# Row-maximum pass of both attention layers computed from the high halves QHI and KQHI, with its waits and column order adapted

A Trainium2 kernel in raw Bass, reviewed for correctness before it was run.

## The reference

~~~python
import numpy as np
import jax
import jax.numpy as jnp
def _softmax(x, axis=-1):
    return jax.nn.softmax(x, axis=axis)
def _gelu(x):
    return jax.nn.gelu(x, approximate=True)
def _silu(x):
    return jax.nn.silu(x)
def _sigmoid(x):
    return jax.nn.sigmoid(x)
def _layernorm(x, axis=-1, eps=1e-05):
    m = jnp.mean(x, axis=axis, keepdims=True)
    v = jnp.var(x, axis=axis, keepdims=True)
    return (x - m) / jnp.sqrt(v + eps)
def _scatter_add(tgt, idx, src, axis=0):
    return tgt.at[idx].add(src)
def _segment_sum(src, seg, n):
    return jax.ops.segment_sum(src, seg, n)
kernel_name = 'mk_cond_resid_d2_seqx_r4_38e995'
def setup_inputs(seed: int=0):
    np.random.seed(seed)
    _w = jnp.asarray
    def _rec_inputs():
        import jax
        import jax.numpy as jnp
        _rk = jax.random.key(seed)
        x = 7.22e-05 + 1 * jax.random.normal(jax.random.fold_in(_rk, 1), (16, 256, 512), jnp.float32)
        _lenS = 256 - jax.random.randint(jax.random.fold_in(_rk, 7), (16,), 0, max(1, 256 // 4) + 1, jnp.int32)
        _lenS2 = 256 - jax.random.randint(jax.random.fold_in(_rk, 8), (16,), 0, max(1, 256 // 4) + 1, jnp.int32)
        cond_2048 = jax.random.bernoulli(jax.random.fold_in(_rk, 11), 0.5063, (16, 512)).astype(jnp.float32)
        return (x, cond_2048)
    x, cond_2048 = _rec_inputs()
    def _L0_cond_setup():
        import jax, jax.numpy as jnp
        import numpy as np
        NH = 8
        NEG = -1e+30
        key = jax.random.key(seed)
        k1, k2, k3, k4 = jax.random.split(key, 4)
        B, D, T = (4, 256, 512)
        x = jax.random.normal(k1, (B, D, T), dtype=jnp.float32)
        mask = jax.random.randint(k2, (B, T), 0, 2).astype(jnp.float32)
        lim = float(np.sqrt(6.0 / (D + D)))
        Wq = jax.random.uniform(k3, (D, D), dtype=jnp.float32, minval=-lim, maxval=lim)
        Wo = jax.random.uniform(k4, (D, D), dtype=jnp.float32, minval=-lim, maxval=lim)
        return {'x': x, 'mask': mask, 'Wq': Wq, 'Wo': Wo}
    _L0_cond_all = _L0_cond_setup()
    _L0_cond_in = {k: v for k, v in _L0_cond_all.items() if k in ('Wq', 'Wo')}
    del _L0_cond_all
    def _L1_cond_setup():
        import jax, jax.numpy as jnp
        import numpy as np
        HEADS = 16
        EPS = 1e-06
        def _rms_norm(x, g):
            xf = x.astype(jnp.float32)
            y = xf * jax.lax.rsqrt(jnp.mean(xf * xf, axis=-1, keepdims=True) + EPS)
            return y.astype(x.dtype) * g
        key = jax.random.key(seed)
        ks = jax.random.split(key, 6)
        b, n, dim, emb_dim = (4, 512, 512, 512)
        d_head = dim // HEADS
        return {'x': jax.random.normal(ks[0], (b, n, dim), jnp.float32), 'emb': jax.random.normal(ks[1], (b, 1, emb_dim), jnp.float32), 'W_emb': jax.random.normal(ks[2], (emb_dim, 2 * dim), jnp.float32) * emb_dim ** (-0.5), 'b_emb': jnp.zeros((2 * dim,), jnp.float32), 'g_norm': jnp.ones((dim,), jnp.float32), 'W_qkv': jax.random.normal(ks[3], (dim, 3 * dim), jnp.float32) * dim ** (-0.5), 'g_q': jnp.ones((d_head,), jnp.float32), 'g_k': jnp.ones((d_head,), jnp.float32), 'W_out': jax.random.normal(ks[4], (dim, dim), jnp.float32) * dim ** (-0.5)}
    _L1_cond_all = _L1_cond_setup()
    _L1_cond_in = {k: v for k, v in _L1_cond_all.items() if k in ('W_emb', 'b_emb', 'g_norm', 'W_qkv', 'g_q', 'g_k', 'W_out')}
    del _L1_cond_all
    return {'x': x, 'cond_2048': cond_2048, 'L0_cond_Wq': _L0_cond_in['Wq'], 'L0_cond_Wo': _L0_cond_in['Wo'], 'L1_cond_W_emb': _L1_cond_in['W_emb'], 'L1_cond_b_emb': _L1_cond_in['b_emb'], 'L1_cond_g_norm': _L1_cond_in['g_norm'], 'L1_cond_W_qkv': _L1_cond_in['W_qkv'], 'L1_cond_g_q': _L1_cond_in['g_q'], 'L1_cond_g_k': _L1_cond_in['g_k'], 'L1_cond_W_out': _L1_cond_in['W_out']}
def reference(x, cond_2048, L0_cond_Wq, L0_cond_Wo, L1_cond_W_emb, L1_cond_b_emb, L1_cond_g_norm, L1_cond_W_qkv, L1_cond_g_q, L1_cond_g_k, L1_cond_W_out):
    import jax
    import jax.numpy as jnp
    def _L0_cond_ref(x, mask, Wq, Wo):
        import jax, jax.numpy as jnp
        import numpy as np
        NH = 8
        NEG = -1e+30
        B, D, T = x.shape
        dk = D // NH
        scale = 1.0 / jnp.sqrt(jnp.asarray(dk, x.dtype))
        xt = jnp.transpose(x, (0, 2, 1))
        q = xt @ Wq.T
        qh = q.reshape(B, T, NH, dk).transpose(0, 2, 1, 3)
        scores = scale * jnp.einsum('bhqd,bhkd->bhqk', qh, qh)
        cmask = mask[:, None, None, :]
        rmask = mask[:, None, :, None]
        logits = (scores * cmask + (1.0 - cmask) * NEG) * rmask
        attn = jax.nn.softmax(logits, axis=-1)
        ctx = jnp.einsum('bhqk,bhkd->bhqd', attn, qh)
        ctx = ctx.transpose(0, 2, 1, 3).reshape(B, T, D)
        out = ctx @ Wo.T
        return jnp.transpose(out, (0, 2, 1))
    def _L1_cond_ref(x, emb, W_emb, b_emb, g_norm, W_qkv, g_q, g_k, W_out):
        import jax, jax.numpy as jnp
        import numpy as np
        HEADS = 16
        EPS = 1e-06
        def _rms_norm(x, g):
            xf = x.astype(jnp.float32)
            y = xf * jax.lax.rsqrt(jnp.mean(xf * xf, axis=-1, keepdims=True) + EPS)
            return y.astype(x.dtype) * g
        b, n, dim = x.shape
        h = HEADS
        d = dim // h
        scale_shift = emb @ W_emb + b_emb
        scale, shift = jnp.split(scale_shift, 2, axis=-1)
        xn = _rms_norm(x, g_norm) * (1.0 + scale) + shift
        qkv = xn @ W_qkv
        qkv = qkv.reshape(b, n, 3, h, d)
        q, k, v = jnp.moveaxis(qkv, 2, 0)
        q = jnp.swapaxes(q, 1, 2)
        k = jnp.swapaxes(k, 1, 2)
        v = jnp.swapaxes(v, 1, 2)
        q = _rms_norm(q, g_q)
        k = _rms_norm(k, g_k)
        logits = jnp.einsum('bhqd,bhkd->bhqk', q, k) * d ** (-0.5)
        attn = jax.nn.softmax(logits, axis=-1)
        o = jnp.einsum('bhqk,bhkd->bhqd', attn, v)
        o = jnp.swapaxes(o, 1, 2).reshape(b, n, dim)
        return o + o @ W_out
    x = x + _L0_cond_ref(x, cond_2048, L0_cond_Wq, L0_cond_Wo)
    x = x + _L1_cond_ref(x, cond_2048[:, None, :], L1_cond_W_emb, L1_cond_b_emb, L1_cond_g_norm, L1_cond_W_qkv, L1_cond_g_q, L1_cond_g_k, L1_cond_W_out)
    return x
_drawn_inputs = setup_inputs
def setup_inputs(seed=0):
    import zlib
    import numpy as np
    out = dict(_drawn_inputs(seed))
    spreads = {'L1_cond_b_emb': (0.0, 0.1),
     'L1_cond_g_norm': (1.0, 0.2),
     'L1_cond_g_q': (1.0, 0.592),
     'L1_cond_g_k': (1.0, 0.6)}
    factors = {}
    for name, (base, spread) in spreads.items():
        noise = np.random.default_rng([zlib.crc32(name.encode()), seed]).standard_normal(out[name].shape)
        drawn = base * np.exp(spread * noise) if base else spread * noise
        out[name] = jnp.asarray(drawn.astype(out[name].dtype))
    for name, factor in factors.items():
        out[name] = (out[name] * factor).astype(out[name].dtype)
    return out
~~~

## The kernel before

This version passed the check below.

Parts that the change does not touch are left out, as marked.

~~~python
from contextlib import ExitStack
import numpy as np
import concourse.bass as bass
from concourse import mybir
F32 = mybir.dt.float32
F32R = mybir.dt.float32r
ALU = mybir.AluOpType
ACT = mybir.ActivationFunctionType
AX = mybir.AxisListType
NB = 16
P = 128
D0, T0 = 256, 512
N1, DM = 256, 512
DH = 32
H0, H1 = D0 // DH, DM // DH
QH = 4
Q0, Q1 = H0 // QH, H1 // QH
KB0, KB1 = T0 // P, N1 // P
SCALE = float(DH) ** -0.5
EPS = 1e-6
NEG = 1e30
MAX_IN = {"A": (6, 5, 5, 0), "B": (0, 5, 5, 6), "C": (6, 5, 5, 0)}
LOOP = (3, NB - 1)
def units(seg, g):
    first = sum(MAX_IN[seg][:g])
    return range(first, first + MAX_IN[seg][g])
class Event:
    def __init__(self, sem, per):
        self.sem, self.per = sem, per
    def at(self, b, n=None):
        n = self.per if n is None else n
        if not isinstance(b, int):
            return b * self.per + n
        return max(0, min(b * self.per + n, NB * self.per))
class Turns:
    def __init__(self, n, uses):
# ... lines 37 to 56 left out
def before(count, n):
    return max(0, count - n) if isinstance(count, int) else count - n
def cond_resid(nc, x, cond, cond_t, wq_t, wo_t, w_emb, b_emb_t, g_norm_t, w_qkv, g_q_t, g_k_t, w_out, out):
    x_v = x.rearrange("b (c p) t -> b p c t", p=P)
    out_v = out.rearrange("b (c p) t -> b p c t", p=P)
    ctx = ExitStack()
    with ctx:
        def sb(name, shape, dt=F32):
            return ctx.enter_context(nc.sbuf_tensor(name, shape, dt))
        def pb(name, shape):
            return ctx.enter_context(nc.psum_tensor(name, shape, F32))
        def ev(name, per):
            return Event(ctx.enter_context(nc.semaphore(name)), per)
        WQ = sb("WQ", [P, 2, D0])
        WO = sb("WO", [P, 2, D0])
        WQKV = sb("WQKV", [P, 4, 3 * DM])
        WOUT = sb("WOUT", [P, 4, DM])
        CT = sb("CT", [P, 4, NB])
        KBIAS = sb("KBIAS", [P, 4, NB])
        KCOL = sb("KCOL", [P, 4])
        BEMB = sb("BEMB", [P, 8])
        GN = sb("GN", [P, 4])
        GQK = sb("GQK", [P, 2])
        AMOD = sb("AMOD", [P, 4, NB])
        SMOD = sb("SMOD", [P, 4, NB])
        IDENT = sb("IDENT", [P, P])
        ONES = sb("ONES", [P, DH])
        A0 = sb("A0", [P, H0, T0], F32R)
        B0 = sb("B0", [P, H0, T0], F32R)
        XIN = sb("XIN", [P, 2, T0])
        CBM = sb("CBM", [P, T0])
        CBR = sb("CBR", [P, T0])
        XMC = sb("XMC", [P, 2, T0])
        XS = sb("XS", [P, 2])
        MEAN = sb("MEAN", [P, 2, NB])
        QHI = sb("QHI", [P, 2, T0], F32R)
        QLO = sb("QLO", [P, 2, T0], F32R)
        QF = sb("QF", [P, 2, T0])
        OUTT = QF
        V0 = sb("V0", [P, 2, KB0, P])
        NM0 = sb("NM0", [P, 2, 16])
        NMT0 = sb("NMT0", [16, 2, P], F32R)
        A1 = sb("A1", [P, QH, Q1, N1], F32R)
        B1 = sb("B1", [P, QH, Q1, N1], F32R)
        X1 = sb("X1", [P, 2, DM])
        X1R = sb("X1R", [P, 2, DM])
        SS = sb("SS", [P, 2])
        RSTD = sb("RSTD", [P, 2])
        YSQ = sb("YSQ", [P, 2, DM])
        XNT = sb("XNT", [P, 4, N1])
        QK = sb("QK", [P, 2, 2 * DM])
        SSQ = sb("SSQ", [P, 2, 2 * H1])
        RQK = sb("RQK", [P, 2, 2 * H1])
        HALF = sb("HALF", [P, 2 * H1])
        KQHI = sb("KQHI", [P, 2, Q1, N1], F32R)
        KQLO = sb("KQLO", [P, 2, Q1, N1], F32R)
        V1 = sb("V1", [P, 2, DM])
        NM1 = sb("NM1", [P, 2 * H1])
        NMT1 = sb("NMT1", [2 * H1, P], F32R)
        R1 = sb("R1", [P, N1])
        OT = sb("OT", [P, Q1, N1])
        E = sb("E", [P, 2, QH, T0])
        WEMB = E[:, :, :, :].rearrange("p a h t -> p (a h t)").rearrange("p (c n) -> p c n", c=4)
        R0 = QK[:, 0, 0:T0]
        TT = QK[:, 0, T0:2 * T0]
        CINV = QK[:, 1, 0:T0]
        PM = [pb(f"PM{k}", [P, 512]) for k in range(2)]
        PS = [pb(f"PS{k}", [P, 512]) for k in range(2)]
        PO = pb("PO", [P, 512])
        PD = pb("PD", [P, 512])
        PX = [pb(f"PX{k}", [P, 512]) for k in range(2)]
# ... lines 128 to 138 left out
        p0_full = ev("p0_full", 3)
        qhi_done = ev("qhi_done", 2)
        qf_done = ev("qf_done", 2)
        stack0_in = [ev(f"stack0_in{q}", 24 * 16) for q in range(Q0)]
        t0_full = ev("t0_full", 2)
        m0_full = ev("m0_full", 32)
        n0_full = ev("n0_full", 2)
        row0_in = [ev(f"row0_in{q}", 16) for q in range(Q0)]
# ... lines 147 to 168 left out
        tq_full = ev("tq_full", 4)
        kqhi_done = ev("kqhi_done", 4)
        stack1_in = ev("stack1_in", 24 * 16)
        m1_full = ev("m1_full", 16)
        n1_full = ev("n1_full", 1)
        row1_in = ev("row1_in", 16)
# ... lines 175 to 178 left out
        max_done = ctx.enter_context(nc.semaphore("max_done"))
        exp_done = ctx.enter_context(nc.semaphore("exp_done"))
        pv_done = ctx.enter_context(nc.semaphore("pv_done"))
        context_taken = ctx.enter_context(nc.semaphore("context_taken"))
        other_taken = [ctx.enter_context(nc.semaphore(f"other_taken{k}")) for k in range(2)]
        maxima = Turns(2, [(("A", u), 0) for u in range(16)] + [(("B", u), -1) for u in range(16)]
                       + [(("C", u), 1) for u in range(16)])
        scores = Turns(2, [(("A", u), 0) for u in range(16)] + [(("B", u), 0) for u in range(16)]
# ... lines 187 to 208 left out
        block = ctx.enter_context(nc.Block())
        @block.tensor
        def _(pe):
            mm, tp = nc.tensor.matmul, nc.tensor.transpose
            def modulation():
                for n in range(8):
                    for c in range(4):
                        last = mm(PX[0][:, n * NB:(n + 1) * NB], WEMB[:, c, n * P:(n + 1) * P], CT[:, c, :],
                                  start=(c == 0), stop=(c == 3))
                last.then_inc(mod_full.sem, 1)
            def project0(i, b):
                pe.wait_ge(xm_done.sem, xm_done.at(b))
                for mt in range(2):
                    pe.wait_ge(taken(("p0", mt)), before(other.nth_of_slot(("p0", mt), i), 1))
                    bank = PX[other.slot(("p0", mt))]
                    for c in range(2):
                        last = mm(bank[:, :], WQ[:, c, mt * P:(mt + 1) * P], XMC[:, c, :], start=(c == 0), stop=(c == 1))
                    last.then_inc(p0_full.sem, 1)
                pe.wait_ge(taken(("mean", 0)), before(other.nth_of_slot(("mean", 0), i), 1))
                pe.wait_ge(xs_done.sem, xs_done.at(b))
                bank = PX[other.slot(("mean", 0))]
                for mt in range(2):
                    for c in range(2):
                        last = mm(bank[:, mt:mt + 1], WQ[:, c, mt * P:(mt + 1) * P], XS[:, c:c + 1],
                                  start=(c == 0), stop=(c == 1))
                last.then_inc(p0_full.sem, 1)
            def values0(i, b, mt):
                pe.wait_ge(taken(("t0", mt)), before(other.nth_of_slot(("t0", mt), i), 1))
                pe.wait_ge(qf_done.sem, qf_done.at(b, mt + 1))
                bank = PX[other.slot(("t0", mt))]
                for kb in range(KB0):
                    last = tp(bank[:, kb * P:(kb + 1) * P], QF[:, mt, kb * P:(kb + 1) * P], IDENT[:, :])
                last.then_inc(t0_full.sem, 1)
            def max0(seg, i, b, q, u):
                h, kb = q * QH + u // KB0, u % KB0
                if u == 0:
                    pe.wait_ge(stack0_in[q].sem, stack0_in[q].at(b))
                pe.wait_ge(max_done, before(maxima.nth((seg, u), i), 2))
                mm(PM[maxima.slot((seg, u))][:, :], A0[0:96, h, kb * P:(kb + 1) * P], B0[0:96, h, :],
                   start=True, stop=True).then_inc(m0_full.sem, 1)
            def max1(i, b, u):
                hq, c = u // Q1, u % Q1
                if u == 0:
                    pe.wait_ge(stack1_in.sem, stack1_in.at(b))
                pe.wait_ge(max_done, before(maxima.nth(("B", u), i), 2))
                bank = PM[maxima.slot(("B", u))]
                for qb in range(2):
                    last = mm(bank[:, qb * N1:(qb + 1) * N1], B1[0:96, hq, c, qb * P:(qb + 1) * P], A1[0:96, hq, c, :],
                              start=True, stop=True)
                last.then_inc(m1_full.sem, 1)
            def rows0(i, b, q):
                pe.wait_ge(taken(("n0", q)), before(other.nth_of_slot(("n0", q), i), 1))
                pe.wait_ge(max_done, maxima.nth(("AC"[q == 0], 15), i))
                tp(PX[other.slot(("n0", q))][0:16, 0:P], NM0[:, q, :], IDENT[:, :]).then_inc(n0_full.sem, 1)
            def rows1(i, b):
                pe.wait_ge(taken(("n1", 0)), before(other.nth_of_slot(("n1", 0), i), 1))
                pe.wait_ge(max_done, maxima.nth(("B", 15), i))
                tp(PX[other.slot(("n1", 0))][0:2 * H1, 0:P], NM1[:, :], IDENT[:, :]).then_inc(n1_full.sem, 1)
            def score0(seg, i, b, q, g, hq):
                u, h = g * QH + hq, q * QH + hq
                if u == 0:
                    pe.wait_ge(row0_in[q].sem, row0_in[q].at(b))
                pe.wait_ge(exp_done, before(scores.nth((seg, u), i), 2))
                mm(PS[scores.slot((seg, u))][:, :], A0[0:97, h, g * P:(g + 1) * P], B0[0:97, h, :],
                   start=True, stop=True).then_inc(s0_full.sem, 1)
            def score1(i, b, c, hq):
                u = c * QH + hq
                if u == 0:
                    pe.wait_ge(row1_in.sem, row1_in.at(b))
                pe.wait_ge(exp_done, before(scores.nth(("C", u), i), 2))
                bank = PS[scores.slot(("C", u))]
                for kb in range(KB1):
                    last = mm(bank[:, kb * N1:(kb + 1) * N1], A1[0:97, hq, c, kb * P:(kb + 1) * P], B1[0:97, hq, c, :],
                              start=True, stop=True)
                last.then_inc(s1_full.sem, 1)
            def context0(seg, i, b, q, g):
                if g == 0:
                    pe.wait_ge(context_taken, before(context.nth(seg, i), 1))
                    pe.wait_ge(taken(("t0", q)), other.nth_of_slot(("t0", q), i - 1))
                pe.wait_ge(exp_done, scores.nth((seg, QH * g + QH - 1), i))
                e = E[:, probs.slot((seg, g)), :, :]
                for bank, ones in ((PO, False), (PD, True)):
                    for h in range(QH):
                        w = ONES[:, :] if ones else V0[:, q, g, h * DH:(h + 1) * DH]
                        last = mm(bank[h * DH:(h + 1) * DH, :], w, e[:, h, :], start=(g == 0), stop=(g == KB0 - 1))
                last.then_inc(pv_done, 1)
            def context1(i, b, c):
                pe.wait_ge(context_taken, before(context.nth(("C", c), i), 1))
                if c == 0:
                    pe.wait_ge(taken(("v1", 1)), other.nth_of_slot(("v1", 1), i))
                pe.wait_ge(exp_done, scores.nth(("C", QH * c + QH - 1), i))
                e = E[:, probs.slot(("C", c)), :, :]
                for bank, ones in ((PO, False), (PD, True)):
                    for kb in range(KB1):
                        for h in range(QH):
                            w = ONES[:, :] if ones else V1[:, kb, c * P + h * DH:c * P + (h + 1) * DH]
                            last = mm(bank[h * DH:(h + 1) * DH, 0:N1], w, e[:, h, kb * N1:(kb + 1) * N1],
                                      start=(kb == 0), stop=(kb == KB1 - 1))
                last.then_inc(pv_done, 1)
            def out0(i, b):
                pe.wait_ge(ctx_done.sem, ctx_done.at(b))
                for mt in range(2):
                    pe.wait_ge(taken(("w0", mt)), before(other.nth_of_slot(("w0", mt), i), 1))
                    bank = PX[other.slot(("w0", mt))]
                    for c in range(2):
                        last = mm(bank[:, :], WO[:, c, mt * P:(mt + 1) * P], XMC[:, c, :], start=(c == 0), stop=(c == 1))
                    last.then_inc(w0_full.sem, 1)
            def norm_rows(i, b):
                pe.wait_ge(y_done.sem, y_done.at(b))
                for k in range(2):
                    pe.wait_ge(taken(("t1", k)), before(other.nth_of_slot(("t1", k), i), 1))
                    bank = PX[other.slot(("t1", k))]
                    for cc in range(2):
                        for t in range(2):
                            c = 2 * k + cc
                            last = tp(bank[:, (2 * cc + t) * P:(2 * cc + t + 1) * P], YSQ[:, t, c * P:(c + 1) * P],
                                      IDENT[:, :])
                    last.then_inc(t1_full.sem, 1)
            def project1(i, b, key, t, part, event):
                pe.wait_ge(taken(key), before(other.nth_of_slot(key, i), 1))
                if key == ("p1", 0):
                    pe.wait_ge(taken(("t1", 1)), other.nth_of_slot(("t1", 1), i - 1))
                bank = PX[other.slot(key)]
                for c in range(4):
                    last = mm(bank[:, :], XNT[:, c, t * P:(t + 1) * P], WQKV[:, c, part * DM:(part + 1) * DM],
                              start=(c == 0), stop=(c == 3))
                last.then_inc(event.sem, 1)
            def heads_rows(i, b):
                pe.wait_ge(qn_done.sem, qn_done.at(b))
                for part in range(2):
                    for k in range(2):
                        key = ("tq", 2 * part + k)
                        pe.wait_ge(taken(key), before(other.nth_of_slot(key, i), 1))
                        bank = PX[other.slot(key)]
                        for cc in range(2):
                            for t in range(2):
                                c = 2 * k + cc
                                last = tp(bank[:, (2 * cc + t) * P:(2 * cc + t + 1) * P],
                                          QK[:, t, part * DM + c * P:part * DM + (c + 1) * P], IDENT[:, :])
                        last.then_inc(tq_full.sem, 1)
            def out1(i, b):
                pe.wait_ge(context_taken, context.nth(("C", 3), b + 1))
                for t in range(2):
                    pe.wait_ge(taken(("w1", t)), before(other.nth_of_slot(("w1", t), i), 1))
                    bank = PX[other.slot(("w1", t))]
                    for c in range(4):
                        last = mm(bank[:, :], OT[:, c, t * P:(t + 1) * P], WOUT[:, c, :], start=(c == 0), stop=(c == 3))
                    last.then_inc(w1_full.sem, 1)
            def group(seg, i, g, s_off, score, m_off, maximum):
                us = list(units(seg, g))
                for k in range(max(QH, len(us))):
                    if k < QH and has(i, s_off):
                        score(g, k)
                    if k < len(us) and has(i, m_off):
# ... lines 363 to 427 left out
            pe.wait_ge(consts_set.sem, 4)
            modulation()
            pe.wait_ge(mod_done.sem, 1)
            pipeline(pe, iteration)
        @block.scalar
        def _(act):
            fn = nc.scalar.activation
            def copy(o, i_):
                return fn(o, i_, ACT.Copy)
            def exps0(seg, i, b, q, g):
                if seg == "A" and g == 0:
                    count_0 = held(act, scores.nth(("B", 15), i - 1))
                    act.wait_ge(ident_set.sem, 3)
                    act.wait_ge(exp_done, count_0)
                    copy(KCOL[:, :].unsqueeze(2), KBIAS[:, :, bass.ds(b, 1)]).then_inc(kcol_done.sem, 1)
                    act.wait_ge(kcol_done.sem, kcol_done.at(b))
                act.wait_ge(pv_done, before(probs.nth((seg, g), i), 2))
                for h in range(QH):
                    u = g * QH + h
                    act.wait_ge(s0_full.sem, s0_full.at(b, 16 * q + u + 1))
                    fn(E[:, probs.slot((seg, g)), h, :], PS[scores.slot((seg, u))][:, :], ACT.Exp,
                       bias=KCOL[:, g:g + 1], scale=SCALE).then_inc(exp_done, 1)
            def exps1(i, b, c):
                act.wait_ge(pv_done, before(probs.nth(("C", c), i), 2))
                for h in range(QH):
                    u = c * QH + h
                    act.wait_ge(s1_full.sem, s1_full.at(b, u + 1))
                    fn(E[:, probs.slot(("C", c)), h, :], PS[scores.slot(("C", u))][:, :], ACT.Exp,
                       scale=SCALE).then_inc(exp_done, 1)
            def split0(i, b):
                for mt in range(2):
                    bank = PX[other.slot(("p0", mt))]
                    act.wait_ge(p0_full.sem, p0_full.at(b, mt + 1))
                    act.wait_ge(stack0_in[mt].sem, stack0_in[mt].at(b - 1))
                    copy(QHI[:, mt, :], bank[:, :]).then_inc(qhi_done.sem, 1)
                    act.wait_ge(t0_full.sem, t0_full.at(b - 1, mt + 1))
                    act.wait_ge(stored.sem, stored.at(b - 3))
                    copy(QF[:, mt, :], bank[:, :]).then_inc(qf_done.sem, 1)
                count_0 = held(act, p0_full.at(b, 3))
                act.wait_ge(ident_set.sem, 3)
                act.wait_ge(p0_full.sem, count_0)
                fn(MEAN[:, :, bass.ds(b, 1)], PX[other.slot(("mean", 0))][:, 0:2].rearrange("p (a o) -> p a o", o=1),
                   ACT.Copy, scale=1.0 / T0).then_inc(taken(("mean", 0)), 1)
            def values0(i, b, mt):
                act.wait_ge(t0_full.sem, t0_full.at(b, mt + 1))
                act.wait_ge(pv_done, probs.nth(("AB"[mt], 3), i))
                copy(V0[:, mt, :, :], PX[other.slot(("t0", mt))][:, :].rearrange("p (k d) -> p k d", k=KB0)) \
                    .then_inc(taken(("t0", mt)), 1)
            def rows0(i, b, q):
                act.wait_ge(n0_full.sem, n0_full.at(b, 1 if q == 0 else 2))
                act.wait_ge(row0_in[q].sem, row0_in[q].at(b - 1))
                copy(NMT0[:, q, :], PX[other.slot(("n0", q))][0:16, 0:P]).then_inc(taken(("n0", q)), 1)
                act.wait_ge(taken(("n0", q)), other.nth_of_slot(("n0", q), i))
                act.dma_start(B0[96:97, q * QH:(q + 1) * QH, :].rearrange("p h (k t) -> p (h k) t", t=P).bitcast(F32),
                              NMT0[:, q, :].bitcast(F32)).then_inc(row0_in[q].sem, 16)
            def rows1(i, b):
                act.wait_ge(n1_full.sem, n1_full.at(b))
                act.wait_ge(row1_in.sem, row1_in.at(b - 1))
                copy(NMT1[:, :], PX[other.slot(("n1", 0))][0:2 * H1, 0:P]).then_inc(taken(("n1", 0)), 1)
                act.wait_ge(taken(("n1", 0)), other.nth_of_slot(("n1", 0), i))
                act.dma_start(B1[96:97, :, :, :].rearrange("p h c (k t) -> p (h c k) t", t=P).bitcast(F32),
                              NMT1[:, :].bitcast(F32)).then_inc(row1_in.sem, 16)
            def heads(i, b):
                for k in range(4):
                    act.wait_ge(p1_full.sem, p1_full.at(b, k + 1))
                    if k % 2 == 0:
                        act.wait_ge(ctx_done.sem, ctx_done.at(b))
                        act.wait_ge(qn_done.sem, qn_done.at(b - 1, k // 2 + 1))
                    if k == 0:
                        act.wait_ge(tq_full.sem, tq_full.at(b - 1))
                    copy(QK[:, k // 2, (k % 2) * DM:(k % 2 + 1) * DM], PX[other.slot(("p1", k))][:, :]) \
                        .then_inc(taken(("p1", k)), 1)
            def values1(i, b, t):
                act.wait_ge(v1_full.sem, v1_full.at(b, t + 1))
                act.wait_ge(pv_done, probs.nth(("C", 3), i - 1))
                copy(V1[:, t, :], PX[other.slot(("v1", t))][:, :]).then_inc(taken(("v1", t)), 1)
            def split1(i, b):
                act.wait_ge(stack1_in.sem, stack1_in.at(b - 1))
                for k in range(4):
                    part, half = k // 2, k % 2
                    act.wait_ge(tq_full.sem, tq_full.at(b, k + 1))
                    fn(KQHI[:, part, 2 * half:2 * half + 2, :],
                       PX[other.slot(("tq", k))][:, :].rearrange("p (c t) -> p c t", c=2),
                       ACT.Copy, scale=GQK[:, part:part + 1]).then_inc(kqhi_done.sem, 1)
            def squares(i, b):
                act.wait_ge(ssq_done.sem, ssq_done.at(b - 1))
                act.wait_ge(y_done.sem, y_done.at(b - 1))
                act.wait_ge(t1_full.sem, t1_full.at(b - 1))
                act.wait_ge(ms_done.sem, ms_done.at(b - 1))
                for t in range(2):
                    act.wait_ge(taken(("w0", t)), other.nth_of_slot(("w0", t), i))
                    fn(YSQ[:, t, :], X1[:, t, :], ACT.Square, accum_out=SS[:, t:t + 1]).then_inc(ss_done.sem, 1)
            def iteration(i):
                if has(i, 0):
                    exps0("A", i, i, 0, 0)
                if has(i, -1):
                    heads(i, i - 1)
                if has(i, 0):
                    exps0("A", i, i, 0, 1)
                    exps0("A", i, i, 0, 2)
                    rows0(i, i, 1)
                if has(i, -1):
                    split1(i, i - 1)
                if has(i, 0):
                    exps0("A", i, i, 0, 3)
                if has(i, 1):
                    split0(i, i + 1)
                if has(i, 0):
                    for g in range(4):
                        exps0("B", i, i, 1, g)
                if has(i, 1):
                    values0(i, i + 1, 0)
                if has(i, -1):
# ... lines 541 to 554 left out
            act.wait_ge(consts_set.sem, 4)
            act.wait_ge(mod_done.sem, 1)
            pipeline(act, iteration)
        @block.vector
        def _(dve):
            v = nc.vector
            def modulation():
                dve.wait_ge(weights_in.sem, 16 * 10)
                dve.wait_ge(ident_set.sem, 3)
                v.memset(ONES[:, :], 1.0).then_inc(consts_set.sem, 1)
                v.memset(A0[96:97, :, :].bitcast(F32), 1.0).then_inc(consts_set.sem, 1)
                v.memset(A1[96:97, :, :, :].bitcast(F32), 1.0).then_inc(consts_set.sem, 1)
                v.tensor_scalar(KBIAS[:, :, :], CT[:, :, :], 1.0, NEG, ALU.subtract, ALU.mult).then_inc(consts_set.sem, 1)
                for c in range(4):
                    blk = WOUT[:, c, c * P:(c + 1) * P]
                    v.tensor_tensor(blk, blk, IDENT[:, :], ALU.add)
                dve.wait_ge(mod_full.sem, 1)
                for n in range(4):
                    v.tensor_scalar(AMOD[:, n, :], PX[0][:, n * NB:(n + 1) * NB], BEMB[:, n:n + 1], 1.0, ALU.add, ALU.add)
                for n in range(4):
                    last = v.tensor_scalar(SMOD[:, n, :], PX[0][:, (4 + n) * NB:(5 + n) * NB], BEMB[:, 4 + n:5 + n], None,
                                           ALU.add)
                last.then_inc(mod_done.sem, 1)
                dve.wait_ge(mod_done.sem, 1)
                for n in range(4):
                    last = v.tensor_scalar(AMOD[:, n, :], AMOD[:, n, :], GN[:, n:n + 1], None, ALU.mult)
                last.then_inc(mod_done.sem, 1)
                dve.wait_ge(mod_done.sem, 2)
            def sums_x(i, b):
                dve.wait_ge(xin_in.sem, xin_in.at(b))
                dve.wait_ge(p0_full.sem, p0_full.at(b - 1))
                v.reduce_sum(XS[:, :], XIN[:, :, :], AX.X).then_inc(xs_done.sem, 1)
            def max0(seg, i, b, q, us):
                for u in us:
                    if u == 0:
                        dve.wait_ge(n0_full.sem, n0_full.at(b - 1, q + 1))
                    dve.wait_ge(m0_full.sem, m0_full.at(b, 16 * q + u + 1))
                    v.tensor_reduce(NM0[:, q, u:u + 1], PM[maxima.slot((seg, u))][:, :], axis=AX.X, op=ALU.max,
                                    negate=True).then_inc(max_done, 1)
            def max1(i, b, us):
                for u in us:
                    if u == 0:
                        dve.wait_ge(n1_full.sem, n1_full.at(b - 1))
                    dve.wait_ge(m1_full.sem, m1_full.at(b, u + 1))
                    v.tensor_reduce(NM1[:, 2 * u:2 * u + 2],
                                    PM[maxima.slot(("B", u))][:, :].rearrange("p (a k) -> p a k", a=2), axis=AX.X,
                                    op=ALU.max, negate=True).then_inc(max_done, 1)
            def split0(i, b):
                for mt in range(2):
                    dve.wait_ge(qf_done.sem, qf_done.at(b, mt + 1))
                    dve.wait_ge(stack0_in[mt].sem, stack0_in[mt].at(b - 1))
                    v.tensor_tensor(QLO[:, mt, :], PX[other.slot(("p0", mt))][:, :], QHI[:, mt, :].bitcast(F32),
                                    ALU.subtract).then_inc(taken(("p0", mt)), 1)
            def context0(i, b, q):
                dve.wait_ge(pv_done, probs.nth(("AB"[q], 3), i))
                dve.wait_ge(cinv_done.sem, cinv_done.at(b))
                dve.wait_ge(rc_done.sem, rc_done.at(b, q))
                dve.wait_ge(tq_full.sem, tq_full.at(b - 1))
                v.tensor_tensor(R0, PD[:, :], CINV, ALU.add).then_inc(dd_done.sem, 1)
                dve.wait_ge(p0_full.sem, p0_full.at(b + 1))
                dve.wait_ge(taken(("mean", 0)), other.nth_of_slot(("mean", 0), i - 1))
                dve.wait_ge(w0_full.sem, w0_full.at(b - 1))
                v.tensor_scalar(XMC[:, q, :], CINV, MEAN[:, q, bass.ds(b, 1)], None, ALU.mult).then_inc(m_done.sem, 1)
                dve.wait_ge(dd_done.sem, dd_done.at(b, q + 1))
                v.reciprocal(R0, R0).then_inc(recip0_done.sem, 1)
                dve.wait_ge(rc_done.sem, rc_done.at(b, q + 1))
                dve.wait_ge(ctx_done.sem, ctx_done.at(b, q))
                v.tensor_tensor(TT, PO[:, :], R0, ALU.mult).then_inc(context_taken, 1)
            def residual0(i, b):
                dve.wait_ge(xres_in.sem, xres_in.at(b))
                for mt in range(2):
                    dve.wait_ge(w0_full.sem, w0_full.at(b, mt + 1))
                    v.tensor_tensor(X1[:, mt, :], PX[other.slot(("w0", mt))][:, :], X1[:, mt, :], ALU.add) \
                        .then_inc(taken(("w0", mt)), 1)
            def modulate(i, b):
                dve.wait_ge(v1_full.sem, v1_full.at(b - 1))
                for k in range(2):
                    dve.wait_ge(t1_full.sem, t1_full.at(b, k + 1))
                    for cc in range(2):
                        c = 2 * k + cc
                        last = v.tensor_scalar(XNT[:, c, :], PX[other.slot(("t1", k))][:, cc * N1:(cc + 1) * N1],
                                               AMOD[:, c, bass.ds(b, 1)], SMOD[:, c, bass.ds(b, 1)],
                                               ALU.mult, ALU.add)
                    last.then_inc(taken(("t1", k)), 1)
            def square_sums(i, b, t):
                dve.wait_ge(sq_done.sem, sq_done.at(b, t + 1))
                dve.wait_ge(rqk_done.sem, rqk_done.at(b - 1, t + 1))
                v.reduce_sum(SSQ[:, t, :], YSQ[:, :, :].rearrange("p a (h d) -> p (a h) d", d=DH), AX.X) \
                    .then_inc(ssq_done.sem, 1)
            def split1(i, b):
                dve.wait_ge(stack1_in.sem, stack1_in.at(b - 1))
                for k in range(4):
                    part, half = k // 2, k % 2
                    dve.wait_ge(kqhi_done.sem, kqhi_done.at(b, k + 1))
                    v.scalar_tensor_tensor(out=KQLO[:, part, 2 * half:2 * half + 2, :].rearrange("p c t -> p (c t)"),
                                           in0=PX[other.slot(("tq", k))][:, :], scalar=GQK[:, part:part + 1],
                                           in1=KQHI[:, part, 2 * half:2 * half + 2, :].rearrange("p c t -> p (c t)")
                                           .bitcast(F32),
                                           op0=ALU.mult, op1=ALU.subtract).then_inc(taken(("tq", k)), 1)
            def context1(i, b, c):
# ... lines 655 to 658 left out
                else:
                    dve.wait_ge(context_taken, context.nth(("C", c - 1), b + 1))
                v.reciprocal(R1[:, :], PD[:, 0:N1]).then_inc(recip1_done.sem, 1)
                dve.wait_ge(recip1_done.sem, recip1_done.at(b, c + 1))
                v.tensor_tensor(OT[:, c, :], PO[:, 0:N1], R1[:, :], ALU.mult).then_inc(context_taken, 1)
            def residual1(i, b):
                dve.wait_ge(x1r_done.sem, x1r_done.at(b))
# ... lines 666 to 713 left out
        def _(pool):
# ... lines 715 to 760 left out
            def norm_heads(i, b, t):
# ... lines 762 to 772 left out
                pool.wait_ge(qn_done.sem, count_1)
                g.tensor_scalar(RQK[:, t, :], SSQ[:, t, :], 1.0 / DH, EPS, ALU.mult, ALU.add).then_inc(msq_done.sem, 1)
                pool.wait_ge(msq_done.sem, msq_done.at(b, t + 1))
                g.tensor_tensor(RQK[:, t, :], RQK[:, t, :], HALF[:, :], ALU.pow).then_inc(rqk_done.sem, 1)
                pool.wait_ge(rqk_done.sem, rqk_done.at(b, t + 1))
                heads = QK[:, t, :].rearrange("p (h d) -> p h d", d=DH)
                g.tensor_tensor(heads, heads, RQK[:, t, :].unsqueeze(2).broadcast_to([P, 2 * H1, DH]), ALU.mult) \
                    .then_inc(qn_done.sem, 1)
            def iteration(i):
# ... lines 782 to 797 left out
        def _(sp):
# ... lines 799 to 822 left out
            def stack0(b, q):
                count_0 = held(sp, qhi_done.at(b, q + 1))
                count_1 = held(sp, other.nth_of_slot(("p0", q), b - 1))
                count_2 = held(sp, s0_full.at(b - 1, 16 * (q + 1)))
                sp.wait_ge(ident_set.sem, 3)
                sp.wait_ge(qhi_done.sem, count_0)
                sp.wait_ge(taken(("p0", q)), count_1)
                sp.wait_ge(s0_full.sem, count_2)
                for hq in range(QH):
                    hi, lo = QHI[hq * DH:(hq + 1) * DH, q, :], QLO[hq * DH:(hq + 1) * DH, q, :]
                    h = q * QH + hq
                    stack(A0[:, h, :], B0[:, h, :], hi, lo, hi, lo, stack0_in[q])
            def stack1(b):
                count_0 = held(sp, kqhi_done.at(b))
                count_1 = held(sp, other.nth_of_slot(("tq", 3), b + 1))
                count_2 = held(sp, s1_full.at(b - 1))
                sp.wait_ge(ident_set.sem, 3)
                sp.wait_ge(kqhi_done.sem, count_0)
                sp.wait_ge(taken(("tq", 3)), count_1)
                sp.wait_ge(s1_full.sem, count_2)
                for hq in range(QH):
                    own = slice(hq * DH, (hq + 1) * DH)
                    stack(A1[:, hq, :, :], B1[:, hq, :, :], KQHI[own, 1, :, :], KQLO[own, 1, :, :],
                          KQHI[own, 0, :, :], KQLO[own, 0, :, :], stack1_in)
            def store(b):
                count_0 = held(sp, other.nth_of_slot(("w1", 1), b + 2))
# ... lines 849 to 875 left out
def kernel(x, cond_2048, L0_cond_Wq, L0_cond_Wo, L1_cond_W_emb, L1_cond_b_emb, L1_cond_g_norm, L1_cond_W_qkv,
# ... lines 877 to 882 left out
    arrays = {
# ... lines 884 to 892 left out
        "g_q_t": np.ascontiguousarray(np.tile(np.asarray(L1_cond_g_q), QH).reshape(P, 1)),
        "g_k_t": np.ascontiguousarray(np.tile(np.asarray(L1_cond_g_k), QH).reshape(P, 1)),
# ... lines 895 to 897 left out
    args = [nc.dram_tensor(n, a.shape, F32, kind="ExternalInput").ap() for n, a in arrays.items()]
    args.append(nc.dram_tensor("out", (NB, D0, T0), F32, kind="ExternalOutput").ap())
# ... lines 900 to 903 left out
~~~

## The change

The row maxima only shift the softmax, so they do not need the full hi/lo product. The change computes them from the rounded high halves with K=32 matmuls that read QHI and KQHI in place. The maximum pass can then start as soon as the split is done, without waiting for the stacking DMAs into A0/B0 and A1/B1. Consecutive units now fall in different 32-row groups of the array, the reduce writes each maximum to its old column, and the splits wait for the maxima before they overwrite the high halves.

~~~diff
--- before.py
+++ after.py
@@ -239,22 +239,22 @@
                 for kb in range(KB0):
                     last = tp(bank[:, kb * P:(kb + 1) * P], QF[:, mt, kb * P:(kb + 1) * P], IDENT[:, :])
                 last.then_inc(t0_full.sem, 1)
             def max0(seg, i, b, q, u):
-                h, kb = q * QH + u // KB0, u % KB0
+                own, kb = slice(u % QH * DH, (u % QH + 1) * DH), u // QH
                 if u == 0:
-                    pe.wait_ge(stack0_in[q].sem, stack0_in[q].at(b))
+                    pe.wait_ge(qhi_done.sem, qhi_done.at(b, q + 1))
                 pe.wait_ge(max_done, before(maxima.nth((seg, u), i), 2))
-                mm(PM[maxima.slot((seg, u))][:, :], A0[0:96, h, kb * P:(kb + 1) * P], B0[0:96, h, :],
+                mm(PM[maxima.slot((seg, u))][:, :], QHI[own, q, kb * P:(kb + 1) * P], QHI[own, q, :],
                    start=True, stop=True).then_inc(m0_full.sem, 1)
             def max1(i, b, u):
-                hq, c = u // Q1, u % Q1
+                own, c = slice(u % QH * DH, (u % QH + 1) * DH), u // QH
                 if u == 0:
-                    pe.wait_ge(stack1_in.sem, stack1_in.at(b))
+                    pe.wait_ge(kqhi_done.sem, kqhi_done.at(b))
                 pe.wait_ge(max_done, before(maxima.nth(("B", u), i), 2))
                 bank = PM[maxima.slot(("B", u))]
                 for qb in range(2):
-                    last = mm(bank[:, qb * N1:(qb + 1) * N1], B1[0:96, hq, c, qb * P:(qb + 1) * P], A1[0:96, hq, c, :],
+                    last = mm(bank[:, qb * N1:(qb + 1) * N1], KQHI[own, 0, c, qb * P:(qb + 1) * P], KQHI[own, 1, c, :],
                               start=True, stop=True)
                 last.then_inc(m1_full.sem, 1)
             def rows0(i, b, q):
                 pe.wait_ge(taken(("n0", q)), before(other.nth_of_slot(("n0", q), i), 1))
@@ -458,8 +458,9 @@
                 for mt in range(2):
                     bank = PX[other.slot(("p0", mt))]
                     act.wait_ge(p0_full.sem, p0_full.at(b, mt + 1))
                     act.wait_ge(stack0_in[mt].sem, stack0_in[mt].at(b - 1))
+                    act.wait_ge(m0_full.sem, m0_full.at(b - 1, 16 * mt + 16))
                     copy(QHI[:, mt, :], bank[:, :]).then_inc(qhi_done.sem, 1)
                     act.wait_ge(t0_full.sem, t0_full.at(b - 1, mt + 1))
                     act.wait_ge(stored.sem, stored.at(b - 3))
                     copy(QF[:, mt, :], bank[:, :]).then_inc(qf_done.sem, 1)
@@ -502,8 +503,9 @@
                 act.wait_ge(pv_done, probs.nth(("C", 3), i - 1))
                 copy(V1[:, t, :], PX[other.slot(("v1", t))][:, :]).then_inc(taken(("v1", t)), 1)
             def split1(i, b):
                 act.wait_ge(stack1_in.sem, stack1_in.at(b - 1))
+                act.wait_ge(m1_full.sem, m1_full.at(b - 1))
                 for k in range(4):
                     part, half = k // 2, k % 2
                     act.wait_ge(tq_full.sem, tq_full.at(b, k + 1))
                     fn(KQHI[:, part, 2 * half:2 * half + 2, :],
@@ -585,19 +587,21 @@
                 dve.wait_ge(p0_full.sem, p0_full.at(b - 1))
                 v.reduce_sum(XS[:, :], XIN[:, :, :], AX.X).then_inc(xs_done.sem, 1)
             def max0(seg, i, b, q, us):
                 for u in us:
+                    k = u % QH * KB0 + u // QH
                     if u == 0:
                         dve.wait_ge(n0_full.sem, n0_full.at(b - 1, q + 1))
                     dve.wait_ge(m0_full.sem, m0_full.at(b, 16 * q + u + 1))
-                    v.tensor_reduce(NM0[:, q, u:u + 1], PM[maxima.slot((seg, u))][:, :], axis=AX.X, op=ALU.max,
+                    v.tensor_reduce(NM0[:, q, k:k + 1], PM[maxima.slot((seg, u))][:, :], axis=AX.X, op=ALU.max,
                                     negate=True).then_inc(max_done, 1)
             def max1(i, b, us):
                 for u in us:
+                    k = u % QH * Q1 + u // QH
                     if u == 0:
                         dve.wait_ge(n1_full.sem, n1_full.at(b - 1))
                     dve.wait_ge(m1_full.sem, m1_full.at(b, u + 1))
-                    v.tensor_reduce(NM1[:, 2 * u:2 * u + 2],
+                    v.tensor_reduce(NM1[:, 2 * k:2 * k + 2],
                                     PM[maxima.slot(("B", u))][:, :].rearrange("p (a k) -> p a k", a=2), axis=AX.X,
                                     op=ALU.max, negate=True).then_inc(max_done, 1)
             def split0(i, b):
                 for mt in range(2):
~~~

## The check

The check is the build for the chip, then a run in the instruction-level simulator with its race detector on. The run must end, and the outputs must be finite and agree with the reference within bounds. The ways it can end:

A. it passes
B. a data race: two accesses to the same memory (SBUF, PSUM or DRAM) that nothing orders, a PSUM bank conflict among them
C. a semaphore race: a wait that different increments can meet, or an increment or clear that is not ordered with a wait and can change what the wait sees
D. deadlock or hang: instructions wait on each other for ever, whether the build finds the cycle, the simulator stops, or the run times out
E. NaN or inf turns up in an output or on the way
F. wrong values: finite, but they differ from the reference by more than the check allows
G. a read of memory that was never written or still holds another tile's data, or an access out of bounds
H. the build refuses the kernel: no space, an operand or instruction that the hardware rules do not allow, or a check of the builder such as low-precision accumulation
I. the chip stops the program with an error

## The review, before the run

**A0/B0 and A1/B1: stacking DMAs against the score matmuls (least trusted).** SP's `stack0` fills rows 0–95 of A0 and B0 with 24 DMAs that increment `stack0_in[q]`. `score0` reads `A0[0:97, ...]` and `B0[0:97, ...]`.

Before the change, PE waited for those DMAs in `max0`, with `pe.wait_ge(stack0_in[q].sem, stack0_in[q].at(b))`. `score0` came later in PE order and inherited that wait. The change replaces it with `qhi_done`, and `score0` itself only has `pe.wait_ge(row0_in[q].sem, row0_in[q].at(b))`.

What `row0_in[q].at(b)` now implies:
- It is raised by ACT's DMA of NMT0 into `B0[96:97]`.
- ACT's `rows0` waits on `n0_full`, on `row0_in` for b-1 and on `taken(("n0", q))`.
- `n0_full` follows `max_done`, which follows `m0_full`, which follows `qhi_done`.

No link in this chain holds `stack0_in[q]` for batch b. The row DMA goes out on ACT's queue and the stacks on SP's. The Trainium skill's DMA page says nothing but the completion semaphore orders DMAs, so the queues give no help.

The remaining visible waits on `stack0_in` are in ACT and DVE `split0`, as `.at(b - 1)`. Batch b's stack is therefore first awaited in `split0(i, i+1)` of iteration b. On ACT that stands after the segment A exponentials, which themselves need `score0` of (b, q=0). It cannot precede the score.

With numbers: for b=0, q=0, `stack0_in[0]` must reach 384 before A0 and B0 are complete. PE waits only for `row0_in[0] >= 16`.

For q=1, units 0 and 1 of segment B wait for the exponentials of A14 and A15. 26 text

**Layer 1 has the same gap.** `max1` drops `stack1_in.at(b)` and `score1` waits only for `row1_in`. The remaining visible waits on `stack1_in` are `.at(b - 1)` in the two `split1` functions, one iteration later. The omitted code could close either gap with its own stack wait, but the old version had no use for one.

Timing probably hides this. Sixteen reduces of 512 PSUM columns take about 10 µs, while the stacks need a few. A happens-before detector still sees an unordered DMA write and PE read.

**Reuse of the high halves: safe.** ACT now waits `m0_full.at(b - 1, 16 * mt + 16)` before rewriting QHI. `m0_full` counts 32 per batch: q=0 in segment C, then q=1 in the next segment A, so the thresholds are monotone. `split1` waits all 16 of `m1_full` for b-1. The stack DMAs' reads are still covered by the `stack*_in.at(b - 1)` waits.

**Deadlock: none found.** The sixteen segment A maxima need no result of the later `split0`. `m1_full` of b-1 belongs to the previous iteration.

**WAR on A0/B0 and on row 96: safe.** SP still waits for `s0_full` or `s1_full` of b-1. The row DMA follows a PE transpose that PE issues after the older scores.

**Indices: safe.** For u=5, `own` is head 1 and kb=1, and k=1*4+1=5 is the old hq*KB0+kb. Over u=0..15 the map is a permutation, and layer 1's `2 * k` matches likewise. `KQHI[own, 0]` is q and `KQHI[own, 1]` is k, as in `stack1`.

**PM banks: safe.** Units u and u+1 use different banks, and u+2 waits for the reduce of u. The two `qb` matmuls share one row group.

**Shapes and operand rules.** K=32 at start partitions 0/32/64/96 is a legal row tile, with M=128 and N≤512. F32R at partition 96 is new in this kernel, a small build risk.

**Numerics: safe.** The same approximate maximum shifts numerator and denominator, and hi·hi is close enough to prevent overflow.

Chances: A 8%, B 82%, C 1%, D 1%, E 1%, F 1%, G 2%, H 4%, I 0%.

Forecast: B

## The result

The version failed with a data race.

~~~text
RaceCondition: Single-core race (core 0)
READ(B0) without proper synchronization with prior op WRITE(B0) that updates stack0_in0 to 64, but this READ only waited on stack0_in0 >= 0. The prior op is SDMA packets on HWDGE queue of SP (qSPDynamicHW) engines 0,1,2,3,4,5,6,7,8,9,10,11,12,13,14,15 (#15 on engine 0).
Prior Instruction I-5515 :  SP DMACopy out=[dt.float32@B0_set:[[4096, 32], [1, 512]]] in=[dt.float32@QHI_set:[[1024, 32], [1, 512]]] queue=qSPDynamicHW mode=Copy oob_is_err=True cce_op=AluOpType.bypass single_packet=False ant_dge_precooked=False  update:S[stack0_in0]+=16
Current Instruction I-151 :  PE Matmult wait:S[exp_done]>=0 out=[dt.float32@PS0_set:[[512, 128], [1, 512]]] in=[dt.float32r@B0_set:[[4096, 97], [1, 512]], dt.float32r@A0_set:[[4096, 97], [1, 128]]] start_tensor_calc=True stop_tensor_calc=True tile_size=(128, 128) tile_position=(0, 0)  update:S[s0_full]++1
~~~

## The repair

A later version passed the same check. Against the failing version:

~~~diff
--- before.py
+++ after.py
@@ -261,25 +261,27 @@
                 pe.wait_ge(max_done, maxima.nth(("AC"[q == 0], 15), i))
                 tp(PX[other.slot(("n0", q))][0:16, 0:P], NM0[:, q, :], IDENT[:, :]).then_inc(n0_full.sem, 1)
             def rows1(i, b):
                 pe.wait_ge(taken(("n1", 0)), before(other.nth_of_slot(("n1", 0), i), 1))
                 pe.wait_ge(max_done, maxima.nth(("B", 15), i))
                 tp(PX[other.slot(("n1", 0))][0:2 * H1, 0:P], NM1[:, :], IDENT[:, :]).then_inc(n1_full.sem, 1)
             def score0(seg, i, b, q, g, hq):
                 u, h = g * QH + hq, q * QH + hq
                 if u == 0:
+                    pe.wait_ge(stack0_in[q].sem, stack0_in[q].at(b))
                     pe.wait_ge(row0_in[q].sem, row0_in[q].at(b))
                 pe.wait_ge(exp_done, before(scores.nth((seg, u), i), 2))
                 mm(PS[scores.slot((seg, u))][:, :], A0[0:97, h, g * P:(g + 1) * P], B0[0:97, h, :],
                    start=True, stop=True).then_inc(s0_full.sem, 1)
             def score1(i, b, c, hq):
                 u = c * QH + hq
                 if u == 0:
+                    pe.wait_ge(stack1_in.sem, stack1_in.at(b))
                     pe.wait_ge(row1_in.sem, row1_in.at(b))
                 pe.wait_ge(exp_done, before(scores.nth(("C", u), i), 2))
                 bank = PS[scores.slot(("C", u))]
                 for kb in range(KB1):
                     last = mm(bank[:, kb * N1:(kb + 1) * N1], A1[0:97, hq, c, kb * P:(kb + 1) * P], B1[0:97, hq, c, :],
                               start=True, stop=True)
                 last.then_inc(s1_full.sem, 1)
             def context0(seg, i, b, q, g):
                 if g == 0:
~~~

## Which parts matter

Each of these was run through the same check:

- only the part of the repair at lines 270 to 270 (from `pe.wait_ge(row0_in[q].sem, row0_in[q].at(b))`) of the failing version: failed with a data race, as before
- only the part of the repair at lines 277 to 277 (from `pe.wait_ge(row1_in.sem, row1_in.at(b))`) of the failing version: failed with a data race, as before

## Why

**The fault.** In the old kernel one wait served two readers. `max0` ran `pe.wait_ge(stack0_in[q].sem, stack0_in[q].at(b))` before its first matmul on A0 and B0. `score0` reads the same tensors later in PE's program, so it was covered without a wait of its own.

The change makes `max0` read `QHI[own, q, ...]` and swaps that wait for `pe.wait_ge(qhi_done.sem, qhi_done.at(b, q + 1))`. That suits the new operands. `score0` still reads `A0[0:97, h, ...]` and `B0[0:97, h, :]`, and its only input wait is `pe.wait_ge(row0_in[q].sem, row0_in[q].at(b))`.

`row0_in` counts only ACT's DMA into row 96 of B0. Its chain runs back through `taken(("n0", q))`, `n0_full`, `max_done` and `m0_full` to `qhi_done`. The 24 DMAs that SP issues from `stack0` for rows 0–95 are nowhere in it.

**The message.** `stack0_in0` is the semaphore for q=0, with 24 * 16 = 384 increments per batch.
- The reported write raises it to 64, so it is the fourth of the 24 DMAs of batch 0, at 16 each. It copies 32 rows from `QHI_set` to `B0_set` on the SP queue.
- The read is the PE matmul from B0 and A0, 97 rows each, into PS0. It "only waited on stack0_in0 >= 0": PE had no ordering with that semaphore at all.
- Its printed wait, `exp_done>=0`, comes from `before(..., 2)` clamped at 0. That fits one of the first two score units; `Turns` is partly left out, so the exact unit is not counted out here.

Layer 1 lost its order in the same way. `max1` gave up `stack1_in.at(b)` for `kqhi_done`, and the only input wait of `score1` is on `row1_in`, while both scores and stacks use A1 and B1.

**The repair.** Two lines put the waits at the remaining readers: `stack0_in[q].at(b)` in `score0` and `stack1_in.at(b)` in `score1`, each at `u == 0`. Later units of the same group follow in PE order.

The threshold is the full count. `stack0` for the next batch first waits for that q's `s0_full` of the current one, and `stack1` likewise for `s1_full`. A later batch's increments therefore cannot fill the count early. This cures the fault, because the scores now start only after the operands have landed. The maxima still start from `qhi_done` and `kqhi_done`.

The runs of parts show that both lines are needed. With only the `score0` line the check still fails with a data race, and with only the `score1` line too. The repaired version keeps the rest of the change: the K=32 maxima, the column index `k`, and the `m0_full` and `m1_full` waits in the splits. None of these caused the failure.

**Not settled.** The messages of the two partial runs are not printed. That the first of them raced on A1 or B1 is inferred from the one line it lacks. Nothing shows whether any score actually read stale bytes in the simulator.

## On a chip

The missing order is real on a chip too: the Trainium skill's DMA page ("DMA: Bandwidth & Descriptors") says that only the full completion count shows that a DMA's data has landed, and PE did not wait for it. If a stack DMA were late, the scores would use whatever those rows of A0/B0 or A1/B1 held before and could give wrong numbers, with no error that the code would raise. Whether the maximum pass is long enough to hide this in practice is not run.

## The review in hindsight

The review was right, and the tool reported its first example: layer 0, batch 0, q=0, PE against SP's stack DMAs. The deciding step was to ask which other reader had relied on the wait being removed: "`score0` came later in PE order and inherited that wait." It then followed `row0_in` back to `qhi_done` link by link and found "No link in this chain holds `stack0_in[q]` for batch b." It also named layer 1, which the partial runs bear out as a second place that needs its own line.

One weak spot is the remark "Timing probably hides this", with stacks that "need a few" microseconds. The reduce time was estimated, but the time of 24 DMAs per group was never worked out. The forecast did not rest on it. Its small build risk for F32R operands at partition 96 did not come about, since the repaired version keeps those matmuls and passes.

## What to carry to other kernels

When a reader moves to another buffer and its wait moves with it, list every later instruction, on that engine or on one that waits for it, that still reads the old buffer, because it may have been ordered only through that wait. For each, follow its remaining waits back to the producer. A semaphore for one row of a tensor says nothing by itself about DMAs that fill the other rows from another queue. Where the same edit is made in two layers, check and repair both: each half of this repair alone still failed.
